# A change to a kernel

A Trainium2 kernel in raw Bass. Each change is traced through the code before it is run; then its result is given, and at the end why.

## The inputs

From the reference program:

~~~python
kernel_name = 'mk_flamingo_gated_d1_seqx_r2_4f3292'
~~~

The reference program's inputs, by name, type and shape:

~~~text
x: float32 [4, 1024, 1024]
ctx_2048: float32 [4, 1024, 1024]
g_xattn: float32 [1]
g_ffn: float32 [1]
L0_xattn_w: float32 [1024]
L0_xattn_u: float32 [1024]
L0_ffn_W0: float32 [4096, 1024]
L0_ffn_bias0: float32 [4096]
L0_ffn_W1: float32 [1024, 4096]
L0_ffn_bias1: float32 [1024]
~~~

## The kernel

This version passes the check below. Parts that the changes do not touch are left out, as marked.

~~~python
from contextlib import ExitStack
import numpy as np
import concourse.bass as bass
from concourse import mybir
ALU = mybir.AluOpType
ACT = mybir.ActivationFunctionType
F32 = mybir.dt.float32
F16 = mybir.dt.float16
P = 128
B, L, H, N = 4, 1024, 1024, 4096
CB = H // P
TILES = L // P
HALF = 512
HT = HALF // P
UNITS = 2 * CB
NB = N // P
Q = 4
STEPS = NB // Q
GROUPS1 = 2 * NB
GROUPS = GROUPS1 + 2 * CB
SLOTS = 4 * NB
BANKS = 3
RING1, RING2 = 5, 3
EPS = 1e-5
W_SCALE = 1024.0
U_MAX = 88.0
SEED = 1e-30
QUARTER = HALF // 2
FIRST = 3 * CB
LAST = FIRST + (B - 1) * UNITS
def chunk(n):
    ch, c = divmod(n, CB)
    if ch < 2:
        return 0, 0, QUARTER * ch, QUARTER, c
    return (ch - 1) // 2, (ch - 1) % 2, 0, HALF, c
LAG = 25
EARLY = ([(0, nb) for nb in range(LAG)] + [(1, nb) for nb in range(12)] +
         [x for j in range(NB - LAG) for x in ((0, LAG + j), (1, 12 + 2 * j), (1, 13 + 2 * j))] +
         [(1, nb) for nb in range(12 + 2 * (NB - LAG), NB)])
AT = {x: i for i, x in enumerate(EARLY)}
EXTRA = len(EARLY) - NB
UNIT_SLOT = {}
ADD_SLOT = {}
LN1_SLOT = {}
MEAN_SLOT = {}
VAR_AFTER, DEV_AFTER, SCALE_AFTER = 6, 8, 11
KEY_SLOT = {}
SECOND, THIRD = LAG - 3, len(EARLY) - 3
def place_front():
    for i, (k, a) in enumerate(((1, 4), (1, 7), (1, 9), (1, 11), (7, 14), (7, 16), (12, 18), (12, 21))):
        UNIT_SLOT[CB + i], ADD_SLOT[CB + i] = k, a
    for i, (k, a) in enumerate(((31, 35), (32, 40), (36, 44), (40, 48), (45, 53), (49, 56), (52, 58), (56, 60))):
        UNIT_SLOT[2 * CB + i], ADD_SLOT[2 * CB + i] = k, a
    at = EXTRA
    for i, k in enumerate((43, 46, 49, 52, 56, 59, 62, 66, 69, 72, 76, 79, 82, 85, 89, 92)):
        UNIT_SLOT[FIRST + i] = at + k
    for i in range(HT):
        LN1_SLOT[2 * HT + i] = at + 33 + i
        LN1_SLOT[3 * HT + i] = at + 52 + 2 * i
    for h in range(2):
        MEAN_SLOT[2 + h] = at + 98 + 13 * h
    for i in range(HT):
        LN1_SLOT[2 * TILES + i] = at + 112 + 2 * i
    for b in (1, 2):
        at, n, T = EXTRA + SLOTS * b, FIRST + UNITS * b, TILES * (b + 1)
        for i, k in enumerate((1, 4, 8, 12, 16, 20, 24, 28, 37, 40, 44, 48, 52, 56, 60, 64)):
            UNIT_SLOT[n + i] = at + k
        for i in range(HT):
            LN1_SLOT[T + HT + i] = at + 20 + 2 * i
            if b + 2 < B:
                LN1_SLOT[T + TILES + i] = at + 112 + 2 * i
        for h in range(2):
            MEAN_SLOT[2 * (b + 1) + h] = at + 72 + 18 * h
    for n in range(FIRST, LAST):
        KEY_SLOT[n] = UNIT_SLOT[n] - 2 if (n - FIRST) % UNITS == 0 else UNIT_SLOT[n - 1]
        ADD_SLOT[n] = UNIT_SLOT[n] + 3
place_front()
def at_slots(slot_of):
    return {k: [n for n in slot_of if slot_of[n] == k] for k in set(slot_of.values())}
UNITS_AT, KEYS_AT, ADDS_AT = at_slots(UNIT_SLOT), at_slots(KEY_SLOT), at_slots(ADD_SLOT)
LN1_AT = {k: T for T, k in LN1_SLOT.items()}
MEAN_AT = {k: half for half, k in MEAN_SLOT.items()}
VAR_AT = {k + VAR_AFTER: half for half, k in MEAN_SLOT.items()}
DEV_AT = {k + DEV_AFTER: half for half, k in MEAN_SLOT.items()}
CENTRE_AT = {k + 1 + i: (half, i) for half, k in MEAN_SLOT.items() for i in range(CB // 2)}
SCALE_AT = {k + SCALE_AFTER + i: (half, i) for half, k in MEAN_SLOT.items() for i in range(CB // 2)}
WITH_UNIT = ((0,), (1,), (2,), (3, 4), (5,), (6,), (7,), (8,))
BEHIND = (9, 10, 11)
PREP_SLOT = {12 + j: s for j, s in enumerate((0, 1, 3, 5, 7, 9, 10, 12, 14, 16, 18, 19, 21))}
PREP_SLOT.update({LAG + j: s for j, s in enumerate((33, 35, 37, 40, 43, 46, 49))})
PREP_AT = {k: g for g, k in PREP_SLOT.items()}
STORE_ORDER = (0, 1, 2, 3, 6, 8, 9, 7, 10, 11, 12, 13, 14, 4, 5, 24, 16, 17, 18, 19, 20, 21, 22, 23, 15, 25, 26,
               27, 28, 29, 30, 31)
STORE_POS = {g: i for i, g in enumerate(STORE_ORDER)}
STORE_POS.update({g: g for g in range(NB, 2 * NB)})
STORE_AT = {3 + 19 * i // 10: g for i, g in enumerate(STORE_ORDER)}
def group_of(b, k):
    if k < GROUPS1:
        return EXTRA + GROUPS * b + k
    return EXTRA + GROUPS * b + GROUPS1 + (k - GROUPS1) // Q if k % Q == Q - 1 else None
def ring_slot(g):
    if g < NB:
        return g % RING1, g // RING1
    slot = (g - NB) % RING2
    return slot, (g - NB) // RING2 + len(range(slot, NB, RING1))
def build(nc, x, xT, vT, consts, wrow, w0, w1, out):
    x2_dram = nc.dram_tensor("x2_dram", (B, CB, P, 2, HALF), F32).ap()
    x2_view = x2_dram.rearrange("b (h c) p u t -> b c u p h t", h=2)
    norms_dram = nc.dram_tensor("norms_dram", (2 * B, HT, P, 2), F32).ap()
    var_dram = nc.dram_tensor("var_dram", (2 * B, 2, HALF), F32).ap()
    parts_dram = nc.dram_tensor("parts_dram", (2 * STEPS, P, 2 * Q * 1024), F16).ap()
    with ExitStack() as ctx:
        def sb(name, shape, dt=F32):
            return ctx.enter_context(nc.sbuf_tensor(name, shape, dt))
        def ps(name, shape, dt=F32):
            return ctx.enter_context(nc.psum_tensor(name, shape, dt))
        def sem(name):
            return ctx.enter_context(nc.semaphore(name))
        def sems(name, n=2):
            return [sem(f"{name}{i}") for i in range(n)]
        share = sb("share", [P, P])
        ident, ident16 = sb("ident", [P, P]), sb("ident16", [P, P], F16)
        small = sb("small", [P, 2 + 3 * CB + NB + B * CB])
        gates, w_, u_ = small[:, 0:2], small[:, 2:2 + CB], small[:, 2 + CB:2 + 2 * CB]
        b0, b1 = small[:, 2 + 2 * CB:2 + 2 * CB + NB], small[:, 2 + 2 * CB + NB:2 + 3 * CB + NB]
        v0 = small[:, 2 + 3 * CB + NB:].rearrange("p (b c) -> p b c", b=B)
        tg = sb("tg", [P, 2])
        power, negt = sb("power", [P, 1]), sb("negt", [P, TILES])
        wn, decay = sb("wn", [P, CB]), sb("decay", [P, CB])
        wp, uu, bonus, shift = sb("wp", [P, CB]), sb("uu", [P, CB]), sb("bonus", [P, CB]), sb("shift", [P, 2, CB])
        grow = sb("grow", [P, H])
# ... lines 132 to 141 left out
        V = sb("V", [P, 2, HALF])
        V4 = V[:, :, :].rearrange("p k (i t) -> p (k i) t", i=2)
        scans = sb("scans", [P, 4 * 2 * (QUARTER + 1)])
        S = scans[:, 0:4 * (HALF + 1)].rearrange("p (j k t) -> p j k t", j=2, k=2)
# ... lines 146 to 148 left out
        XT = sb("XT", [P, CB, L], F16)
        DT = sb("DT", [P, NB, L], F16)
        stage = sb("stage", [P, RING2, 1024])
        W = sb("W", [P, 2, 2, Q, 1024], F16)
# ... lines 153 to 157 left out
        acc = [accs[:, i, :] for i in range(BANKS)]
        front = [ps(f"front{i}", [P, 2, HALF]) for i in range(2)]
        back = ps("back", [P, CB, P], F16)
        s_const, s_wrow = sem("s_const"), sem("s_wrow")
        s_pool0, s_dve0, s_act0 = (sem(f"s_{n}") for n in ("pool0", "dve0", "act0"))
        x_landed, v4_landed, v_landed = sems("x_landed", HT), sems("v4_landed", 4), sems("v_landed")
        xT_landed = sems("xT_landed", 8)
# ... lines 165 to 170 left out
        kc_done, ks_done, k_ready = sem("kc_done"), sem("ks_done"), sem("k_ready")
        kt_done, e_ready, y_done, x2_done = (sem(n) for n in ("kt_done", "e_ready", "y_done", "x2_done"))
        seeded, ev_done, q_done, p_done, den_done, num_done, rec_done, saved = (
            sem(n) for n in ("seeded", "ev_done", "q_done", "p_done", "den_done", "num_done", "rec_done", "saved"))
        x2t_done, xt_done, xt_copied = sem("x2t_done"), sem("xt_done"), sem("xt_copied")
        sum_done, mean_done, centred, squared, added, var_done, dev_ready, dev_done, scaled = (
            sem(n) for n in ("sum_done", "mean_done", "centred", "squared", "added", "var_done", "dev_ready",
# ... lines 178 to 183 left out
        def unit_banks(n):
            if n >= 2 * CB:
                pair = front[n % 2]
                return pair[:, 0, :], pair[:, 1, :]
            bank = front[n % 4 // 2 if n >= CB else 0][:, n % 2, :]
            return bank[:, 0:QUARTER], bank[:, QUARTER:]
        def scan_of(n):
            return S4[:, n % 4, :, :] if n < 2 * CB else S[:, n % 2, :, :]
        def token_banks(T):
            if T == 0:
                return accs[:, 0:2, :]
            return front[(1, 0, 1)[T - 1] if T < HT else T % 2][:, :, :]
        def normalised(engine, T):
            if T in (0, 4, 6):
                engine.wait_ge(xh0_ready, {0: 1, 4: 2, 6: 3}[T])
            else:
                engine.wait_ge(xh_ready, {1: 1, 2: 2, 3: 3, 5: 4, 7: 5}[T])
        def channel_bank(T):
            return acc[2].bitcast(F16).rearrange("p (c t) -> p c t", c=CB) if T == 1 else back[:, :, :]
        def piece(g, part):
            if g >= NB:
                return W[:, (g // Q) % 2, part, g % Q:g % Q + 1, :]
            i = g if g < LAG else 8 + g - LAG
            if i < 4:
                return X2h[:, CB + 2 * i + part:CB + 2 * i + part + 1, :]
            if i < 6:
                at = 4 * (i - 4) + 2 * part
                return XT[:, at:at + 2, HALF:]
            if 8 <= i < 16:
                return W[:, (i - 8) // Q, part, i % Q:i % Q + 1, :]
            if 16 <= i < 24:
                at = 4 * (i - 16) + 2 * part
                return DT[:, at:at + 2, HALF:]
            at = 8 * {6: 1, 7: 2, 24: 3}[i] + 4 * part
            return DT[:, at:at + 4, QUARTER:HALF]
        def piece_block(g, part, c):
            ap = piece(g, part)
            per = CB // ap.shape[1]
            return ap[:, c // per, P * (c % per):P * (c % per + 1)]
        def stored(engine, g):
            engine.wait_ge(w_stored[STORE_POS[g] % 8], 32 * (STORE_POS[g] // 8 + 1))
        def parts_to_w(engine, s):
            engine.dma_start(W[:, s % 2, :, :, :].rearrange("p a q n -> p (a q n)"), parts_dram[s])\
                .then_inc(w_landed[s % 2], 16)
        @block.sync
        def _(sp):
            def load_x(T):
                half, slot = T // HT, T % HT if T < TILES else T % 2
                if HT <= T < TILES + 2:
                    sp.wait_ge(kt_done, CB * (1 if T < HT + 2 else 2 if T < TILES else 3))
                if T >= TILES + 2:
                    sp.wait_ge(bn_done[0], 2 * (T - 1))
                sp.dma_start(xin[:, slot, :], x[T]).then_inc(x_landed[slot], 16)
            def store_norms(T):
                sp.wait_ge(rstd_done[0], T + 1)
                sp.dma_start(norms_dram[T // HT, T % HT], mv[:, 0, T % 2, :]).then_inc(norms_stored[T % 2], 16)
            def load_norms(half):
                for i in range(2):
                    sp.wait_ge(norms_stored[i], 16 * (half - 1) * HT // 2)
                if half >= 4:
                    sp.wait_ge(k_ready, CB * (half - 3))
                else:
                    sp.wait_ge(kt_done, FIRST)
                row = norms_dram[half:half + 1].rearrange("o a p k -> o (a p k)")
                sp.dma_start(xin[:, 2 + half % 2, :], row.to_broadcast([P, 2 * HALF])).then_inc(norms_landed[half % 2], 16)
            def load_v(n):
                b, h, off, w, c = chunk(n)
                if n < 2 * CB:
                    if n >= 4:
                        sp.wait_ge(ev_done, n - 3)
                    sp.dma_start(V4[:, n % 4, :], vT[b, c][:, off:off + w]).then_inc(v4_landed[n % 4], 16)
                else:
                    sp.wait_ge(ev_done, max(n - 1, 2 * CB))
                    sp.dma_start(V[:, n % 2, :], vT[b, CB * h + c]).then_inc(v_landed[n % 2], 16)
# ... lines 258 to 272 left out
            def store_x2(n):
                b, h, _, _, c = chunk(n)
                i = CB * h + c
                sp.wait_ge(x2_done, n + 1)
                sp.dma_start(x2_dram[b, i // 2], X2[:, i - 1:i + 1, :]).then_inc(x2_stored[b % 2], 16)
            def load_piece(g):
                slot, n = ring_slot(g)
                if n:
                    sp.wait_ge(lo_done, NB if g < NB + RING2 and g >= NB else g - (RING1 if g < NB else RING2) + 1)
                src = w0[g] if g < NB else w1[g - NB]
                sp.dma_start(ring[slot], src).then_inc(wst_landed[slot], 16)
            def store_piece(g):
                pos = STORE_POS[g]
                sp.wait_ge(lo_done, g + 1)
                if pos >= 8:
                    sp.wait_ge(w_stored[pos % 8], 32 * (pos // 8))
                to = parts_dram[g // Q].rearrange("p (a q n) -> p a q n", a=2, q=Q)[:, :, g % Q, :]
                hi, lo = piece(g, 0), piece(g, 1)
                for part, ap in enumerate((hi, lo)):
                    sp.dma_start(to[:, part, :].rearrange("p (k n) -> p k n", k=ap.shape[1]), ap)\
                        .then_inc(w_stored[pos % 8], 16)
            def load_parts(s, groups):
                sp.wait_ge(mm_done, groups)
                parts_to_w(sp, s)
            def load_xo(b, s):
                if b or s >= 2:
                    sp.wait_ge(out_stored[s % 2], 16 * (HT * b + s // 2))
                sp.wait_ge(x2_stored[b % 2], 16 * CB * (b // 2 + 1))
                if b == 0 and s < 2:
                    sp.wait_ge(lo_done, NB)
                sp.dma_start(xo[:, s % 2, :].rearrange("p (h t) -> p h t", h=2), x2_view[b, s // 2, s % 2])\
                    .then_inc(xo_landed[s % 2], 16)
            def store_out(b, s):
                sp.wait_ge(out_added, 2 * CB * b + 2 * (s + 1))
                sp.dma_start(out[b, s], xo[:, s % 2, :]).then_inc(out_stored[s % 2], 16)
            load_x(0)
            sp.dma_start(grow[:, :], wrow).then_inc(s_wrow, 16)
            load_x(1)
            for n in range(2):
                load_v(n)
            for g in range(RING1):
                load_piece(g)
            for n in range(2, 4):
                load_v(n)
            for n in range(4):
                load_xT(n)
            for T in range(2, HT):
                load_x(T)
            for n in range(4, CB):
                load_xT(n)
            for n in range(CB):
                load_v(n + 4)
                for g in WITH_UNIT[n]:
                    load_piece(g + RING1)
                if n >= 2:
                    load_xT(n + 6)
            for g in BEHIND:
                load_piece(g + RING1)
            for b in range(B):
                for k in range(0 if b else -EXTRA, SLOTS):
                    K = EXTRA + SLOTS * b + k
# ... lines 334 to 337 left out
                    if b == 0:
                        if k == NB - Q + 1:
                            for g in range(Q):
                                stored(sp, g)
                                stored(sp, LAG + g)
                            load_parts(0, AT[1, LAG + Q - 1] + 1)
                        if k == NB + 2 * Q:
                            for g in range(NB, NB + RING2):
                                load_piece(g)
                        g = None
                        if GROUPS1 - Q < k <= GROUPS1:
                            g = NB + k - GROUPS1 + Q - 1
                        elif GROUPS1 < k <= SLOTS - 2 * Q and (k - GROUPS1 - 1) % (2 * Q) < Q:
                            g = NB + Q * ((k - GROUPS1 - 1) // (2 * Q) + 1) + (k - GROUPS1 - 1) % (2 * Q)
                        if g is not None:
# ... lines 353 to 377 left out
                    if K - 1 in LN1_AT and LN1_AT[K - 1] >= TILES:
                        T = LN1_AT[K - 1]
# ... lines 380 to 427 left out
        def _(pool):
# ... lines 429 to 439 left out
            def seed(n):
                b, h, off, _, c = chunk(n)
                if h or off:
                    pool.wait_ge(saved, CB * (b + n // CB - 1 if b == 0 else b + 1) + c + 1)
                nc.gpsimd.tensor_copy(scan_of(n)[:, :, 0], state[:, c, :] if h or off else seeds[:, b, c, :])\
                    .then_inc(seeded, 1)
            def rstd_of(i, T):
                pool.wait_ge(ve_done[i], T + 1)
                to = mv[:, 0, T % 2, 1:2] if i == 0 and T >= TILES else rstd[:, i, T % 2, 1:2]
                nc.gpsimd.tensor_tensor(to, rstd[:, i, T % 2, 0:1], power[:, :], ALU.pow)\
                    .then_inc(rstd_done[i], 1)
            def residual(n):
                b, h, off, w, c = chunk(n)
                p, y = scan_of(n)[:, 0, 0:w], scan_of(n)[:, 1, 0:w]
                pool.wait_ge(y_done, n + 1)
                if b == 0:
                    pool.wait_ge(num_done, n + 1)
                    nc.gpsimd.tensor_tensor(y, p, y, ALU.mult).then_inc(yq_done, 1)
                    pool.wait_ge(yq_done, n + 1)
                pool.wait_ge(xT_landed[n % 8], 16 * (n // 8 + 1))
                slot = X2[:, CB * h + c, off:off + w]
                nc.gpsimd.tensor_tensor(slot, slot, y, ALU.add).then_inc(x2_done, 1)
                half = 2 * b + h
                if n >= FIRST and c:
                    pool.wait_ge(x2_done, n + 1)
                    if c == 1 and half >= 4:
                        pool.wait_ge(scaled, CB * (half - 3))
                    if c > 1:
                        pool.wait_ge(sum_done, (CB - 1) * (half - 2) + c - 1)
                    nc.gpsimd.tensor_tensor(total[:, half % 2, :], X2[:, CB * h + c - 1, :] if c == 1 else
                                            total[:, half % 2, :], slot, ALU.add).then_inc(sum_done, 1)
                if h == 0:
                    if n >= CB:
                        pool.wait_ge(seeded, n + 1 if b == 0 else n - CB + 1)
                    nc.gpsimd.tensor_copy(state[:, c, :], scan_of(n)[:, :, w]).then_inc(saved, 1)
                follows = {2 * CB - 4: None, 2 * CB - 3: 2 * CB, 2 * CB - 2: None, 2 * CB - 1: 2 * CB + 1}.get(
                    n, n + 4 if n < 2 * CB else n + 2)
                if follows is not None and follows < LAST:
                    pool.wait_ge(x2_done, n + 1)
                    seed(follows)
            def lo_piece(g):
                pool.wait_ge(ws_done, g + 1)
                hi, lo = piece(g, 0), piece(g, 1)
                staged = ring[ring_slot(g)[0]].rearrange("p (k n) -> p k n", k=hi.shape[1])
                nc.gpsimd.tensor_tensor(lo, staged, hi, ALU.subtract).then_inc(lo_done, 1)
            def deviation(half):
                pool.wait_ge(var_landed, 16 * (half - 1))
                if half > 2:
                    pool.wait_ge(dev_stored, 16 * (half - 2))
                nc.gpsimd.tensor_tensor(tokens[:, 1, :], tokens[:, 0, :], power[:, :].to_broadcast([P, HT]), ALU.pow)\
                    .then_inc(dev_done, 1)
            rstd_of(0, 0)
            pool.wait_ge(s_const, 16)
            nc.gpsimd.tensor_tensor(seeds[:, :, :, 0], seeds[:, :, :, 1], v0, ALU.mult).then_inc(s_pool0, 1)
            pool.wait_ge(s_pool0, 8)
            pool.wait_ge(s_act0, 1)
            nc.gpsimd.tensor_tensor(seeds[:, :, :, 0], seeds[:, :, :, 0],
                                    tg[:, 0:1].to_broadcast([P, B * CB]).rearrange("p (b c) -> p b c", b=B),
                                    ALU.mult).then_inc(s_pool0, 1)
            pool.wait_ge(s_pool0, 9)
            rstd_of(0, 1)
            for n in range(4):
                seed(n)
            for n in range(CB):
                if n < CB - 1:
                    for g in WITH_UNIT[n]:
                        lo_piece(g)
                residual(n)
            rstd_of(0, 2)
            rstd_of(1, 0)
            rstd_of(1, 1)
            rstd_of(0, 3)
            for g in WITH_UNIT[CB - 1] + BEHIND:
                lo_piece(g)
            for b in range(B):
                for k in range(0 if b else -EXTRA, SLOTS):
                    K = EXTRA + SLOTS * b + k
                    if K == SECOND:
                        rstd_of(0, 4)
                        rstd_of(1, 2)
                        rstd_of(1, 3)
                        for T in range(5, 8):
                            rstd_of(0, T)
                    if K == THIRD:
                        for T in range(4, 8):
                            rstd_of(1, T)
                    if K + 1 in LN1_AT:
                        rstd_of(0, LN1_AT[K + 1])
                    if K == LN1_SLOT[TILES]:
                        pool.wait_ge(xn_ready, TILES)
                        nc.gpsimd.iota(ramp, [[-1, HALF]], base=0, channel_multiplier=0,
                                       allow_small_or_imprecise_dtypes=True).then_inc(ramp_ready, 1)
                    for n in ADDS_AT.get(K, ()):
                        residual(n)
                    if K in DEV_AT:
                        deviation(DEV_AT[K])
                    if K in PREP_AT:
                        lo_piece(PREP_AT[K])
                    if b == 0 and GROUPS1 - Q <= k < GROUPS1:
                        lo_piece(NB + k - GROUPS1 + Q)
                    if b == 0 and GROUPS1 <= k < SLOTS - 2 * Q and k % (2 * Q) < Q:
                        lo_piece(NB + Q * ((k - GROUPS1) // (2 * Q) + 1) + k % Q)
        @block.scalar
        def _(act):
            act.dma_start(small[:, :], consts).then_inc(s_const, 16)
            act.wait_ge(s_const, 16)
            nc.scalar.activation(tg[:, :], gates, ACT.Tanh).then_inc(s_act0, 1)
            act.wait_ge(s_wrow, 16)
            nc.scalar.activation(grow[:, :], grow[:, :], ACT.Relu).then_inc(s_act0, 1)
            NORM_AT = {SECOND + 3: 4, SECOND + 5: 5, SECOND + 6: 6, SECOND + 8: 7}
            def norm_x(T):
                act.wait_ge(offset_done, T + 1)
                row = xin[:, T % HT, :]
                nc.scalar.activation(row, row, ACT.Identity, bias=offset[:, T:T + 1],
                                     scale=rstd[:, 0, T % 2, 1:2]).then_inc(xn_done, 1)
            def exps(n):
                b, h, _, _, c = chunk(n)
                if b == 0:
                    act.wait_ge(kt_done, n + 1)
                else:
                    act.wait_ge(k_ready, n - FIRST + 1)
                if n == 0:
                    act.wait_ge(s_dve0, 6)
                lack = 1 if b and h else 0
                bank = unit_banks(n)[0]
                nc.scalar.activation(bank, bank, ACT.Exp, bias=shift[:, lack, c:c + 1]).then_inc(e_ready, 1)
            def norm_x2(T):
                act.wait_ge(offset2_done, {0: 1, 4: 2, 6: 3}[T])
                if T:
                    act.wait_ge(xt_done, T - 1)
                nc.scalar.activation(xhs[T % 2], token_banks(T).rearrange("p h c -> p (h c)"), ACT.Identity,
                                     bias=offset2[:, :], scale=rstd[:, 1, T % 2, 1:2]).then_inc(xh0_ready, 1)
            def copy_xt(T):
                act.wait_ge(xt_done, T + 1)
                if T == HT:
                    stored(act, 4)
                    stored(act, 5)
                nc.scalar.activation(XT[:, :, P * T:P * (T + 1)], channel_bank(T), ACT.Copy).then_inc(xt_copied, 1)
            def square(half, c):
                act.wait_ge(centred, CB * (half - 2) + c + 1)
                if half > 2 or c >= 2:
                    act.wait_ge(added, CB * (half - 2) + c - 1)
                nc.scalar.activation(front[1][:, c % 2, :], X2[:, CB * (half % 2) + c, :], ACT.Square)\
                    .then_inc(squared, 1)
            def load_parts(s, groups):
                act.wait_ge(mm_done, groups)
                parts_to_w(act, s)
            def hi_piece(g):
                s = g // Q
                slot, n = ring_slot(g)
                act.wait_ge(wst_landed[slot], 16 * (n + 1))
                if LAG <= g < NB:
                    act.wait_ge(mm_done, AT[1, g - LAG + 8] + 1)
                    stored(act, g - LAG + 8)
                elif s >= STEPS:
                    v = s - STEPS
                    act.wait_ge(mm_done, EXTRA + (GROUPS1 - Q * (2 - v) + Q if v < 2 else GROUPS1 + 2 * (v - 1)))
                    if v >= 2:
                        stored(act, g - 2 * Q)
                hi = piece(g, 0)
                staged = ring[slot].rearrange("p (k n) -> p k n", k=hi.shape[1])
                nc.scalar.activation(hi, staged, ACT.Copy, scale=W_SCALE).then_inc(hi_done, 1)
                act.wait_ge(hi_done, g + 1)
                nc.scalar.activation(ring[slot], ring[slot], ACT.Copy, scale=W_SCALE).then_inc(ws_done, 1)
            def gelu_early(m):
                quarter, nb = EARLY[m]
                act.wait_ge(mm_done, m + 1)
                if quarter and nb in (8, 16, 24):
                    stored(act, {8: 6, 16: 7, 24: 24}[nb])
                nc.scalar.activation(DT[:, nb, QUARTER * quarter:QUARTER * (quarter + 1)],
                                     acc[m % BANKS][:, 0:QUARTER], ACT.Gelu,
                                     bias=b0[:, nb:nb + 1], scale=1.0 / W_SCALE).then_inc(acc_drained, 1)
            def gelu(b, k):
                m = EXTRA + GROUPS * b + k
                half, nb = divmod(k, NB) if b == 0 else (k % 2, k // 2)
                act.wait_ge(mm_done, m + 1)
                nc.scalar.activation(DT[:, nb, HALF * half:HALF * (half + 1)], acc[m % BANKS], ACT.Gelu,
                                     bias=b0[:, nb:nb + 1], scale=1.0 / W_SCALE).then_inc(acc_drained, 1)
            def round_e(b, g):
                m = EXTRA + GROUPS * b + GROUPS1 + g
                act.wait_ge(mm_done, m + 1)
                if b or g >= 2:
                    act.wait_ge(out_added, 2 * CB * b + g - 1)
                nc.scalar.activation(e16[:, g % 2, :], acc[m % BANKS], ACT.Identity,
                                     bias=b1[:, g // 2:g // 2 + 1], scale=1.0 / W_SCALE).then_inc(acc_drained, 1)
            norm_x(0)
            act.wait_ge(s_dve0, 2)
            nc.scalar.activation(decay[:, :], wn[:, :], ACT.Exp).then_inc(s_act0, 1)
            act.wait_ge(s_dve0, 4)
            nc.scalar.activation(bonus[:, :], uu[:, :], ACT.Exp).then_inc(s_act0, 1)
            norm_x(1)
            for n in range(CB):
                exps(n)
                for g in WITH_UNIT[n]:
                    hi_piece(g)
            hi_piece(BEHIND[0])
            norm_x(2)
            norm_x2(0)
            norm_x(3)
            copy_xt(0)
            copy_xt(1)
            for g in BEHIND[1:]:
                hi_piece(g)
            for b in range(B):
                for k in range(0 if b else -EXTRA, SLOTS):
                    K = EXTRA + SLOTS * b + k
                    if (b, k) in ((0, NB), (1, 0)):
                        for slot in range(8):
                            act.wait_ge(w_stored[slot], 32 * (NB // 8) * (b + 1))
                    if b == 0 and NB <= k < 2 * NB - Q and k % Q == 0:
                        load_parts((k - NB) // Q + 1, EXTRA + k)
                    if b and k % (2 * Q) == 0 and not (b == B - 1 and k == SLOTS - 2 * Q):
                        load_parts((k // (2 * Q) + 1) % (2 * STEPS),
                                   EXTRA + GROUPS * b if k == 0 else group_of(b, k - 1) + 1)
                    for n in UNITS_AT.get(K, ()):
                        exps(n)
                    if K in (SECOND + 2, SECOND + 3):
                        copy_xt(K - SECOND)
                    if K in NORM_AT:
                        norm_x(NORM_AT[K])
                    for T in {THIRD + 1: (4,), THIRD + 2: (5,), THIRD + 3: (6, 7)}.get(K, ()):
                        copy_xt(T)
                    if K in (THIRD, THIRD + 1):
# ... lines 663 to 667 left out
                    if K < len(EARLY):
                        gelu_early(K)
                    elif k < GROUPS1:
                        gelu(b, k)
                    elif k % Q == Q - 1:
                        round_e(b, (k - GROUPS1) // Q)
                    if K in PREP_AT:
                        hi_piece(PREP_AT[K])
                    if b == 0 and GROUPS1 - Q - 1 <= k < GROUPS1 - 1:
                        hi_piece(NB + k - GROUPS1 + Q + 1)
                    if b == 0 and GROUPS1 - 1 <= k < SLOTS - 2 * Q - 1 and (k + 1) % (2 * Q) < Q:
                        hi_piece(NB + Q * ((k + 1 - GROUPS1) // (2 * Q) + 1) + (k + 1) % Q)
        @block.vector
        def _(dve):
            def stats_of(i, T, halves):
                for h in range(2):
                    nc.vector.bn_stats(stats[:, i, h, :], halves[h]).then_inc(bn_done[i], 1)
            def moments(i, T):
                dve.wait_ge(bn_done[i], 2 * T + 2)
                if i == 0 and T >= TILES + 2:
                    dve.wait_ge(norms_stored[T % 2], 16 * ((T - TILES) // 2))
                elif i == 0 and T >= 2:
                    dve.wait_ge(xn_done, T - 1)
# ... lines 691 to 697 left out
            def sums_x(T):
                slot = T % HT if T < TILES else T % 2
                dve.wait_ge(x_landed[slot], 16 * (T // HT + 1) if T < TILES else 16 * ((T - TILES) // 2 + 3))
                if T >= 1:
                    dve.wait_ge(mv_done[0], T)
                stats_of(0, T, [xin[:, slot, 0:HALF], xin[:, slot, HALF:H]])
            def stats_x(T):
                sums_x(T)
                moments(0, T)
            def offset_x(T):
                dve.wait_ge(rstd_done[0], T + 1)
                nc.vector.tensor_scalar(offset[:, T:T + 1], mv[:, 0, T % 2, 0:1], rstd[:, 0, T % 2, 1:2], -1.0,
                                        ALU.mult, ALU.mult).then_inc(offset_done, 1)
            def lessen_x(T):
                row = xin[:, T % HT, :]
                dve.wait_ge(xn_done, T + 1)
                if T == 0:
                    dve.wait_ge(s_act0, 2)
                nc.vector.scalar_tensor_tensor(row, grow[:, :], negt[:, T % TILES:T % TILES + 1], row,
                                               ALU.mult, ALU.add).then_inc(xn_ready, 1)
            def sums_x2(T):
                dve.wait_ge(x2t_done, T + 1)
                if T >= 1:
                    dve.wait_ge(mv_done[1], T)
                rows = token_banks(T)
                stats_of(1, T, [rows[:, 0, :], rows[:, 1, :]])
            def stats_x2(T):
                sums_x2(T)
                moments(1, T)
            def offset_x2(T):
                dve.wait_ge(rstd_done[1], T + 1)
                if T > HT:
                    normalised(dve, T - 2)
                nc.vector.tensor_scalar(offset2[:, :], mv[:, 1, T % 2, 0:1], rstd[:, 1, T % 2, 1:2], -1.0,
                                        ALU.mult, ALU.mult).then_inc(offset2_done, 1)
            def norm_x2(T):
                dve.wait_ge(rstd_done[1], T + 1)
                if T >= 2:
                    dve.wait_ge(xt_done, T - 1)
                nc.vector.tensor_scalar(xhs[T % 2], token_banks(T).rearrange("p h c -> p (h c)"),
                                        mv[:, 1, T % 2, 0:1], rstd[:, 1, T % 2, 1:2],
                                        ALU.subtract, ALU.mult).then_inc(xh_ready, 1)
            def keys(n):
                b, h, _, _, c = chunk(n)
                half, i = 2 * b + h, CB * h + c
                E = unit_banks(n)[0]
                m, r = norms[half % 2][:, :, 0], norms[half % 2][:, :, 1]
                if i == 0:
                    if b == 1:
                        normalised(dve, TILES - 2)
                        normalised(dve, TILES - 1)
                    else:
                        dve.wait_ge(dev_ready, 2 * (b - 1))
                    dve.wait_ge(ramp_ready, 1)
                else:
                    dve.wait_ge(y_done, n - 1)
                dve.wait_ge(xT_landed[n % 8], 16 * (n // 8 + 1))
                dve.wait_ge(norms_landed[half % 2], 16 * (half // 2))
                at = n - FIRST + 1
                nc.vector.tensor_tensor(E, X2[:, i, :], m, ALU.subtract).then_inc(kc_done, 1)
                dve.wait_ge(kc_done, at)
                nc.vector.tensor_tensor(E, E, r, ALU.mult).then_inc(ks_done, 1)
                dve.wait_ge(ks_done, at)
                nc.vector.scalar_tensor_tensor(E, ramp, wp[:, c:c + 1], E, ALU.mult, ALU.add).then_inc(k_ready, 1)
            def unit(n):
                j, w, c = n % 2, chunk(n)[3], n % CB
                E, EV = unit_banks(n)
# ... lines 765 to 794 left out
            def centre(half, c):
                b = half // 2
                slot = X2[:, CB * (half % 2) + c, :]
                if c == 0:
                    dve.wait_ge(mean_done, half - 1)
                    dve.wait_ge(x2_stored[b % 2], 16 * CB * (b // 2 + 1))
                nc.vector.tensor_tensor(slot, slot, front[0][:, 0, :], ALU.subtract).then_inc(centred, 1)
            def add_square(half, c):
                dve.wait_ge(squared, CB * (half - 2) + c + 1)
                if c == 0:
                    if half > 2:
                        dve.wait_ge(var_done, half - 2)
                    nc.vector.tensor_copy(squares, front[1][:, 0, :]).then_inc(added, 1)
                else:
                    dve.wait_ge(added, CB * (half - 2) + c)
                    nc.vector.tensor_tensor(squares, squares, front[1][:, c % 2, :], ALU.add).then_inc(added, 1)
            def variance(half):
                dve.wait_ge(var_done, half - 1)
                nc.vector.tensor_scalar(total[:, half % 2, :], front[0][:, 1, :], EPS, None, ALU.add)\
                    .then_inc(dev_ready, 1)
            def scale(half, c):
                b, h = divmod(half, 2)
                if c == 0:
                    dve.wait_ge(dev_landed, 16 * (half - 1))
                    dve.wait_ge(mm_done, EXTRA + GROUPS * (b - 1) + GROUPS1)
                nc.vector.tensor_tensor(XT[:, c, HALF * h:HALF * (h + 1)], X2[:, CB * h + c, :],
                                        total[:, h, :], ALU.mult).then_inc(scaled, 1)
            def add_out(b, g):
                s, half = divmod(g, 2)
                dve.wait_ge(acc_drained, EXTRA + GROUPS * b + GROUPS1 + g + 1)
                dve.wait_ge(xo_landed[s % 2], 16 * (HT * b + s // 2 + 1))
                o = xo[:, s % 2, HALF * half:HALF * (half + 1)]
                nc.vector.scalar_tensor_tensor(o, e16[:, half, :], tg[:, 1:2], o, ALU.mult, ALU.add)\
                    .then_inc(out_added, 1)
            stats_x(0)
            sums_x(1)
            offset_x(0)
            moments(0, 1)
            dve.wait_ge(s_const, 16)
            nc.vector.tensor_scalar(wp[:, :], w_, 0.0, None, ALU.max).then_inc(s_dve0, 1)
            nc.vector.tensor_scalar(wn[:, :], w_, 0.0, None, ALU.min).then_inc(s_dve0, 1)
            dve.wait_ge(s_dve0, 2)
            nc.vector.tensor_tensor(uu[:, :], u_, wp[:, :], ALU.add).then_inc(s_dve0, 1)
            offset_x(1)
            dve.wait_ge(s_dve0, 3)
            nc.vector.tensor_scalar(uu[:, :], uu[:, :], U_MAX, None, ALU.min).then_inc(s_dve0, 1)
            dve.wait_ge(s_pool0, 7)
            lessen_x(0)
            dve.wait_ge(s_dve0, 4)
            nc.vector.tensor_scalar(shift[:, 0, :], uu[:, :], 0.0, -0.5, ALU.max, ALU.mult).then_inc(s_dve0, 1)
            dve.wait_ge(s_dve0, 5)
            nc.vector.scalar_tensor_tensor(shift[:, 1, :], wp[:, :], float(-HALF), shift[:, 0, :],
                                           ALU.mult, ALU.add).then_inc(s_dve0, 1)
            lessen_x(1)
            dve.wait_ge(s_act0, 4)
            for n in range(CB):
                unit(n)
            stats_x(2)
            stats_x2(0)
            sums_x2(1)
            offset_x2(0)
            moments(1, 1)
            offset_x(2)
            norm_x2(1)
            stats_x(3)
            lessen_x(2)
            offset_x(3)
            lessen_x(3)
            for b in range(B):
                for k in range(0 if b else -EXTRA, SLOTS):
                    K = EXTRA + SLOTS * b + k
                    if K == SECOND:
                        stats_x(4)
                        stats_x2(2)
                        stats_x2(3)
                        norm_x2(2)
                        offset_x(4)
                        norm_x2(3)
                        for T in range(5, 8):
                            stats_x(T)
                            offset_x(T)
                            lessen_x(T - 1)
                        lessen_x(7)
                    if K == THIRD:
                        for T in (4, 6):
                            stats_x2(T)
                            sums_x2(T + 1)
                            offset_x2(T)
                            moments(1, T + 1)
                            norm_x2(T + 1)
                    if K + 1 in LN1_AT:
                        stats_x(LN1_AT[K + 1])
                    for n in KEYS_AT.get(K, ()):
                        keys(n)
                    for n in UNITS_AT.get(K, ()):
                        unit(n)
                    if K in CENTRE_AT:
# ... lines 892 to 908 left out
        def _(pe):
            def transpose_piece(n, T):
                c, j = n % CB, T % 2 if n < 2 * CB else T % HT
                bank = unit_banks(n)[0]
                return nc.tensor.transpose(bank[:, P * j:P * (j + 1)], xin[:, T % HT, P * c:P * (c + 1)], ident[:, :])
            def unit(n):
                ch, c = divmod(n, CB)
                tiles = ((0, 1), (2, 3), range(HT, TILES))[ch]
                if c == 0:
                    pe.wait_ge(xn_ready, tiles[-1] + 1)
                if ch == 1 and c in (2, 3):
                    normalised(pe, 1)
                elif ch == 1 and c >= 4:
                    pe.wait_ge(y_done, n - 3)
                elif ch == 2 and c < 2:
                    normalised(pe, 2 + c)
                else:
                    pe.wait_ge(y_done, n - 1)
                for T in tiles:
                    mm = transpose_piece(n, T)
                mm.then_inc(kt_done, 1)
            def token_piece(T, c):
                return nc.tensor.transpose(token_banks(T)[:, c // HT, P * (c % HT):P * (c % HT + 1)],
                                           X2[:, CB * (T // HT) + c, P * (T % HT):P * (T % HT + 1)], ident[:, :])
            def tokens_x2(T):
                ready = (2 if T < HT else 3) * CB
                pe.wait_ge(x2_done, ready)
                pe.wait_ge(y_done, ready)
                normalised(pe, T - 2)
                for c in range(CB):
                    mm = token_piece(T, c)
                mm.then_inc(x2t_done, 1)
            def channels_x2(T):
                normalised(pe, T)
                if T > 1:
                    pe.wait_ge(xt_copied, T)
                for c in range(CB):
                    mm = nc.tensor.transpose(channel_bank(T)[:, c, :], xhs[T % 2][:, P * c:P * (c + 1)], ident16[:, :])
                mm.then_inc(xt_done, 1)
            def means(half):
                pe.wait_ge(sum_done, (CB - 1) * (half - 1))
                pe.wait_ge(y_done, FIRST + UNITS * (half // 2))
                if half % 2:
                    pe.wait_ge(dev_ready, half - 2)
                nc.tensor.matmul(front[0][:, 0, :], share[:, :], total[:, half % 2, :], start=True, stop=True)\
                    .then_inc(mean_done, 1)
            def variances(half):
                pe.wait_ge(added, CB * (half - 1))
                nc.tensor.matmul(front[0][:, 1, :], share[:, :], squares, start=True, stop=True)\
                    .then_inc(var_done, 1)
            def group_early(m):
                quarter, nb = EARLY[m]
                pe.wait_ge(lo_done, nb + 1)
                if m >= BANKS:
                    pe.wait_ge(acc_drained, m - BANKS + 1)
                for c in range(CB):
                    for part in range(2):
                        mm = nc.tensor.matmul(acc[m % BANKS][:, 0:QUARTER], piece_block(nb, part, c),
                                              XT[:, c, QUARTER * quarter:QUARTER * (quarter + 1)],
                                              start=(c == 0 and part == 0), stop=(c == CB - 1 and part == 1))
                mm.then_inc(mm_done, 1)
            def group1(b, k):
                m = EXTRA + GROUPS * b + k
                if b == 0:
                    half, nb = divmod(k, NB)
                    if nb % Q == 0:
                        pe.wait_ge(w_landed[(nb // Q) % 2], 16 * (nb // Q // 2 + 1))
                else:
                    nb, half = divmod(k, 2)
                    if k % (2 * Q) == 0:
                        pe.wait_ge(w_landed[(nb // Q) % 2], 16 * (Q + CB * (b - 1) + nb // Q // 2 + 1))
                if m >= BANKS:
                    pe.wait_ge(acc_drained, m - BANKS + 1)
                for c in range(CB):
                    for part in range(2):
# ... lines 984 to 987 left out
            def quarter2(b, k):
# ... lines 989 to 991 left out
                if b == 0 and half == 0:
                    pe.wait_ge(lo_done, NB + Q * s + q + 1)
                if b and half == 0 and q == 0:
                    pe.wait_ge(w_landed[s % 2], 16 * (Q + CB * (b - 1) + Q + s // 2 + 1))
                if q == 0:
                    pe.wait_ge(acc_drained, m - BANKS + 1)
                if g == 0 and q == Q - 1:
                    pe.wait_ge(acc_drained, EXTRA + GROUPS * b + GROUPS1)
                for c in range(CB):
                    nb = CB * q + c
# ... lines 1002 to 1005 left out
                if q == Q - 1:
                    mm.then_inc(mm_done, 1)
            pe.wait_ge(s_pool0, 7)
            for T in range(2):
                pe.wait_ge(xn_ready, T + 1)
                for n in range(2):
                    mm = transpose_piece(n, T)
                    if T == 1:
                        mm.then_inc(kt_done, 1)
            for n in range(2, CB + 2):
                if n < CB:
                    unit(n)
                c = n - 2
                pe.wait_ge(x2_done, c + 1)
                for T in range(2):
                    mm = token_piece(T, c)
# ... lines 1022 to 1025 left out
            for b in range(B):
                for k in range(0 if b else -EXTRA, SLOTS):
                    K = EXTRA + SLOTS * b + k
# ... lines 1029 to 1049 left out
                    if k == 0 and b:
                        pe.wait_ge(scaled, UNITS * b)
                    if K in (0, LAG, len(EARLY)):
                        pe.wait_ge(xt_copied, {0: 2, LAG: HT, len(EARLY): TILES}[K])
                    if K < len(EARLY):
                        group_early(K)
# ... lines 1056 to 1059 left out
def kernel(x, ctx_2048, g_xattn, g_ffn, L0_xattn_w, L0_xattn_u, L0_ffn_W0, L0_ffn_bias0, L0_ffn_W1,
# ... lines 1061 to 1063 left out
    def blocks(v, n):
        return np.asarray(v).reshape(n, P).T
    def units(v):
        return np.asarray(v).reshape(B, 2, HALF, CB, P).transpose(0, 1, 3, 4, 2).reshape(B, UNITS, P, HALF)
# ... lines 1068 to 1082 left out
    args = {n: nc.dram_tensor(f"{n}_in", a.shape, mybir.dt.from_np(a.dtype), kind="ExternalInput").ap()
            for n, a in arrays.items()}
    out = nc.dram_tensor("out", (B, CB, P, L), F32, kind="ExternalOutput").ap()
# ... lines 1086 to 1089 left out
~~~

## The check

Each version is built for the chip and then run in the instruction-level simulator with its race detector on. The run must end, and the outputs must be finite and agree with the reference within bounds. A version can fail by a data race, a semaphore race, a deadlock, NaN or inf, wrong values, a read of memory that it has not written, or a refusal by the build. The simulator fills memory that was never written with NaN and refuses most reads of bytes that still belong to an earlier tile.

## Change 1, to the kernel above

~~~diff
--- before.py
+++ after.py
@@ -47,9 +47,9 @@
 KEY_SLOT = {}
 SECOND, THIRD = LAG - 3, len(EARLY) - 3
 def place_front():
-    for i, (k, a) in enumerate(((1, 4), (1, 7), (1, 9), (1, 11), (7, 14), (7, 16), (12, 18), (12, 21))):
+    for i, (k, a) in enumerate(((2, 5), (2, 7), (2, 10), (2, 12), (8, 14), (8, 16), (13, 19), (13, 21))):
         UNIT_SLOT[CB + i], ADD_SLOT[CB + i] = k, a
-    for i, (k, a) in enumerate(((31, 35), (32, 40), (36, 44), (40, 48), (45, 53), (49, 56), (52, 58), (56, 60))):
+    for i, (k, a) in enumerate(((31, 36), (32, 40), (36, 44), (40, 48), (45, 53), (49, 57), (53, 59), (57, 60))):
         UNIT_SLOT[2 * CB + i], ADD_SLOT[2 * CB + i] = k, a
     at = EXTRA
     for i, k in enumerate((43, 46, 49, 52, 56, 59, 62, 66, 69, 72, 76, 79, 82, 85, 89, 92)):
@@ -86,7 +86,7 @@
 SCALE_AT = {k + SCALE_AFTER + i: (half, i) for half, k in MEAN_SLOT.items() for i in range(CB // 2)}
 WITH_UNIT = ((0,), (1,), (2,), (3, 4), (5,), (6,), (7,), (8,))
 BEHIND = (9, 10, 11)
-PREP_SLOT = {12 + j: s for j, s in enumerate((0, 1, 3, 5, 7, 9, 10, 12, 14, 16, 18, 19, 21))}
+PREP_SLOT = {12 + j: s for j, s in enumerate((0, 2, 4, 6, 8, 10, 12, 14, 16, 17, 19, 21, 22))}
 PREP_SLOT.update({LAG + j: s for j, s in enumerate((33, 35, 37, 40, 43, 46, 49))})
 PREP_AT = {k: g for g, k in PREP_SLOT.items()}
 STORE_ORDER = (0, 1, 2, 3, 6, 8, 9, 7, 10, 11, 12, 13, 14, 4, 5, 24, 16, 17, 18, 19, 20, 21, 22, 23, 15, 25, 26,
@@ -199,7 +199,8 @@
             else:
                 engine.wait_ge(xh_ready, {1: 1, 2: 2, 3: 3, 5: 4, 7: 5}[T])
         def channel_bank(T):
-            return acc[2].bitcast(F16).rearrange("p (c t) -> p c t", c=CB) if T == 1 else back[:, :, :]
+            bank = {1: acc[2], 7: front[0][:, 0, :]}.get(T)
+            return back[:, :, :] if bank is None else bank.bitcast(F16).rearrange("p (c t) -> p c t", c=CB)
         def piece(g, part):
             if g >= NB:
                 return W[:, (g // Q) % 2, part, g % Q:g % Q + 1, :]
@@ -306,8 +307,8 @@
                 sp.wait_ge(out_added, 2 * CB * b + 2 * (s + 1))
                 sp.dma_start(out[b, s], xo[:, s % 2, :]).then_inc(out_stored[s % 2], 16)
             load_x(0)
+            load_x(1)
             sp.dma_start(grow[:, :], wrow).then_inc(s_wrow, 16)
-            load_x(1)
             for n in range(2):
                 load_v(n)
             for g in range(RING1):
@@ -501,15 +502,15 @@
             for n in range(4):
                 seed(n)
             for n in range(CB):
-                if n < CB - 1:
-                    for g in WITH_UNIT[n]:
-                        lo_piece(g)
+                for g in WITH_UNIT[n]:
+                    lo_piece(g)
                 residual(n)
             rstd_of(0, 2)
             rstd_of(1, 0)
             rstd_of(1, 1)
+            lo_piece(BEHIND[0])
             rstd_of(0, 3)
-            for g in WITH_UNIT[CB - 1] + BEHIND:
+            for g in BEHIND[1:]:
                 lo_piece(g)
             for b in range(B):
                 for k in range(0 if b else -EXTRA, SLOTS):
@@ -518,6 +519,7 @@
                         rstd_of(0, 4)
                         rstd_of(1, 2)
                         rstd_of(1, 3)
+                    if K == LAG:
                         for T in range(5, 8):
                             rstd_of(0, T)
                     if K == THIRD:
@@ -544,8 +546,6 @@
             act.dma_start(small[:, :], consts).then_inc(s_const, 16)
             act.wait_ge(s_const, 16)
             nc.scalar.activation(tg[:, :], gates, ACT.Tanh).then_inc(s_act0, 1)
-            act.wait_ge(s_wrow, 16)
-            nc.scalar.activation(grow[:, :], grow[:, :], ACT.Relu).then_inc(s_act0, 1)
             NORM_AT = {SECOND + 3: 4, SECOND + 5: 5, SECOND + 6: 6, SECOND + 8: 7}
             def norm_x(T):
                 act.wait_ge(offset_done, T + 1)
@@ -623,6 +623,8 @@
                 nc.scalar.activation(e16[:, g % 2, :], acc[m % BANKS], ACT.Identity,
                                      bias=b1[:, g // 2:g // 2 + 1], scale=1.0 / W_SCALE).then_inc(acc_drained, 1)
             norm_x(0)
+            act.wait_ge(s_wrow, 16)
+            nc.scalar.activation(grow[:, :], grow[:, :], ACT.Relu).then_inc(s_act0, 1)
             act.wait_ge(s_dve0, 2)
             nc.scalar.activation(decay[:, :], wn[:, :], ACT.Exp).then_inc(s_act0, 1)
             act.wait_ge(s_dve0, 4)
@@ -632,14 +634,13 @@
                 exps(n)
                 for g in WITH_UNIT[n]:
                     hi_piece(g)
-            hi_piece(BEHIND[0])
-            norm_x(2)
+            for g in BEHIND:
+                hi_piece(g)
             norm_x2(0)
-            norm_x(3)
             copy_xt(0)
             copy_xt(1)
-            for g in BEHIND[1:]:
-                hi_piece(g)
+            norm_x(2)
+            norm_x(3)
             for b in range(B):
                 for k in range(0 if b else -EXTRA, SLOTS):
                     K = EXTRA + SLOTS * b + k
@@ -857,8 +858,8 @@
             offset_x(2)
             norm_x2(1)
             stats_x(3)
+            offset_x(3)
             lessen_x(2)
-            offset_x(3)
             lessen_x(3)
             for b in range(B):
                 for k in range(0 if b else -EXTRA, SLOTS):
@@ -872,8 +873,8 @@
                         norm_x2(3)
                         for T in range(5, 8):
                             stats_x(T)
+                            lessen_x(T - 1)
                             offset_x(T)
-                            lessen_x(T - 1)
                         lessen_x(7)
                     if K == THIRD:
                         for T in (4, 6):
@@ -940,7 +941,9 @@
                 mm.then_inc(x2t_done, 1)
             def channels_x2(T):
                 normalised(pe, T)
-                if T > 1:
+                if T == 7:
+                    normalised(pe, 6)
+                elif T > 1:
                     pe.wait_ge(xt_copied, T)
                 for c in range(CB):
                     mm = nc.tensor.transpose(channel_bank(T)[:, c, :], xhs[T % 2][:, P * c:P * (c + 1)], ident16[:, :])
~~~

### Trace

1. Hunks in order.
- `place_front`: `UNIT_SLOT`/`ADD_SLOT` of units 8..23 move by a slot or so.
- `PREP_SLOT`: pieces 12..24 now sit at slots 0,2,...,21,22.
- `channel_bank(7)` becomes `front[0][:, 0, :]` as F16 instead of `back`.
- SP: `load_x(1)` goes before the `wrow` DMA.
- Pool prologue: `lo_piece(8)` goes before `residual(7)`; `lo_piece(9)` goes before `rstd_of(0, 3)`.
- Pool loop: `rstd_of(0, 5..7)` moves from `K == SECOND` (22) to `K == LAG` (25).
- ACT: the Relu on `grow` (`s_wrow`, `s_act0`) moves behind `norm_x(0)`.
- ACT prologue: pieces 9..11, `norm_x2(0)`, `copy_xt(0)`, `copy_xt(1)`, `norm_x(2)`, `norm_x(3)`.
- DVE prologue: `offset_x(3)` goes before `lessen_x(2)`.
- DVE at `SECOND`: `lessen_x(T - 1)` goes before `offset_x(T)`.
- PE `channels_x2(7)`: `normalised(pe, 6)` replaces the `xt_copied` wait.

2. Constants. `EARLY` has 25 + 12 + 21 + 6 = 64 entries, so `EXTRA` = 32, `SECOND` = 22, `THIRD` = 61. `NORM_AT` = {25: 4, 27: 5, 28: 6, 30: 7}.

3. Relu move. ACT order of `s_act0` increments is still Tanh 1, Relu 2, `decay` 3, `bonus` 4. `lessen_x(0)` waits `s_act0 >= 2` before reading `grow`. `norm_x(0)` needs `offset_done >= 1`, from `offset_x(0)`, which DVE issues before `lessen_x(0)`. The SP swap touches separate semaphores, `x_landed[1]` and `s_wrow`. No cycle here.

4. Prologue cycle? ACT `hi_piece(9..11)` needs `wst_landed`; `load_piece(11)` has slot 1, n = 2, and waits `lo_done >= 11 - 5 + 1 = 7`, from pieces Pool handles inside its unit loop. Pool `lo_piece(8)` needs `ws_done >= 9` from ACT's `hi_piece(8)` after `exps(7)`, whose wait is `kt_done >= 8`; PE `unit(7)` waits `y_done >= 6`, not on `residual(7)`. `norm_x2(0)` needs `offset2_done >= 1`: DVE `offset_x2(0)` needs `rstd_of(1, 0)`, which Pool issues before `lo_piece(9)`. DVE `stats_x(3)` runs `moments(0, 3)`, waiting `xn_done >= 2`, already met by `norm_x(1)`. `offset_x(3)` needs `rstd_of(0, 3)`, behind `lo_piece(9)`, whose `ws_done >= 10` ACT gave earlier. `copy_xt(1)` needs `xt_done >= 2`, so `xh_ready >= 1` from DVE `norm_x2(1)`, which precedes `lessen_x(2)`. The late `norm_x(2)` therefore blocks nothing that ACT itself waits for.

5. Does `rstd[:, 0, 1, :]` get overwritten before `norm_x(1)` reads it? `rstd_of(0, 3)` waits `ve_done[0] >= 4`, which comes behind the `xn_done >= 2` wait in `moments(0, 3)`; the rest of `moments` is left out. That printed wait covers the reader.

6. The loop around slots 22 to 25. DVE at K = 22 issues `stats_x(4)`, `stats_x2(2)`, `stats_x2(3)`, `norm_x2(2)`, `offset_x(4)`, `norm_x2(3)`, then for T = 5: `stats_x(5)` (`xn_done >= 4`, prologue), `lessen_x(4)` (`xn_done >= 5`), `offset_x(5)` (`rstd_done[0] >= 6`). Can ACT reach `norm_x(4)` at K = 25? It passes `gelu_early(22..24)` first, and each needs `group_early(m)` with `lo_done >= m + 1`. Piece 22 is prepared at slot 19, piece 23 at slot 21, piece 24 at slot 22.

7. Piece 24. ACT at K = 22 runs `gelu_early(22)` then `hi_piece(24)`; its load waits `lo_done >= 20`, met at slot 14. Pool at K = 22 issues `rstd_of(0, 4)`, `rstd_of(1, 2)`, `rstd_of(1, 3)`, then `lo_piece(24)`. These three need only DVE work ahead of `lessen_x(4)`. Had `rstd_of(0, 6)` stayed at 22, it would need `xn_done >= 5`, and `lo_piece(24)` behind it would close a cycle; the move to K = 25 removes it. At K = 25 Pool gives `rstd_done[0] = 6` from `stats_x(5)`. ACT `norm_x(4)` needs `offset_done >= 5`, given. Then `offset_x(5)`, `stats_x(6)` (`xn_done >= 5`), `lessen_x(5)` waits for `norm_x(5)` at K = 27, which needs `offset_done >= 6`, given, and `gelu_early(25, 26)`, needing `xt_copied >= 4` from `copy_xt(2, 3)` at K = 24, 25. `offset_x(6)` feeds `norm_x(6)` at 28; `offset_x(7)` follows `lessen_x(6)` and feeds `norm_x(7)` at 30. The chain runs forward. The SP slots of `load_x(4..7)` are left out; their printed waits `kt_done >= 8` and `>= 16` concern units 8..15, placed at slots 2..13.

8. Unit and add slots. Units 8..11 at slot 2, 12 and 13 at 8, 14 and 15 at 13. Seeds come from `residual(n)` with `follows = n + 4`: unit 12 needs `residual(8)` at 5, unit 13 `residual(9)` at 7, unit 14 `residual(10)` at 10, unit 15 `residual(11)` at 12; each precedes its unit. `residual(13)` at 16 seeds 16, `residual(15)` at 21 seeds 17. Then n + 2: adds at 36, 40, 44, 48, 53, 57 seed units at 36, 40, 45, 49, 53, 57. Equal slots are on different engines, and `residual(n)` waits only on `y_done >= n + 1`. Order of `x2_done` and `lo_done` increments stays ascending in n and g. The DVE `unit` body is partly left out.

9. New operand. `front[0][:, 0, :]` is 512 fp32, one bank; as F16 it is 1024 elements, `[P, 8, 128]`, the form of `acc[2]`. The writer is a PE transpose of F16 data with unit step and runs of 128, the aligned-pair case the Trainium skill's page "PSUM — Partial Sum Buffer" gives as landing correctly. All eight c blocks are written before `xt_done` reaches 8, which `copy_xt(7)` awaits.

10. Earlier users of that bank. `token_banks(6)` is `front[0]`. Its readers: DVE `stats_x2(6)` and ACT `norm_x2(6)`. The latter waits `offset2_done >= 3`, from `offset_x2(6)`, behind `rstd_done[1] >= 7` and the statistics. `normalised(pe, 6)` waits `xh0_ready >= 3`, the increment of that activation. Both readers are finished before the transpose writes. `back` is untouched by T = 7, so the lost `xt_copied >= 7` wait protects nothing there.

11. Later users. After `copy_xt(7)` at K = 64, who writes `front[0]`? `unit_banks(24)` is `front[0]`, E = `[:, 0, :]`, written by DVE `keys(24)` at `KEY_SLOT` = 32 + 43 - 2 = 73: `nc.vector.tensor_tensor(E, X2[:, i, :], m, ALU.subtract)`. `chunk(24)` gives b = 1, h = 0, c = 0, so i = 0. Its waits: `xh0_ready >= 3`, `xh_ready >= 5`, `ramp_ready`, `xT_landed[0] >= 64`, `norms_landed[0] >= 16`. None names `xt_done` or `xt_copied`.

12. Is there an indirect order? `xh_ready = 5` is what releases `channels_x2(7)`, so it precedes the PE write. `ramp_ready` follows `xn_ready >= 8`, from slot 30. `load_norms(2)` waits `norms_stored` and `kt_done >= 24`, earlier than slot 61. `norms_stored` follows `rstd_done[0]` for T = 8..11 at slots 65..68, a DVE/Pool/SP chain: `load_x(8)` waits `kt_done >= 24`, `load_x(10)` waits `bn_done[0]`. DVE slots 62..73 print no wait on `mm_done` or `acc_drained` (`add_out` belongs to k >= 64, K >= 96). Pool has no `lo_piece` between slot 49 and K = 92. SP's `load_parts(0, AT[1, 28] + 1)` waits `mm_done >= 49`, since `EARLY[46..51]` are (1, 26..31): correction, the three blocks give 25 + 12 + 21 = 58, so (1, 28) is index 60 and the wait is `mm_done >= 61` at k = 29, K = 61. That covers PE through group 60 only. The PE slot of `channels_x2(7)`, `load_xT` and other SP slot lines are left out. On printed lines, the first edge behind `copy_xt(7)` is `pe.wait_ge(xt_copied, TILES)` at K = 64, and nothing printed carries a `mm_done >= 65` to DVE before `keys(24)`.

13. Weighing. No deadlock follows from steps 4, 7 and 8. The one open fault: DVE's write of `front[0][:, 0, :]` in `keys(24)` against PE's transposes for T = 7 and ACT's read in `copy_xt(7)`, with no printed semaphore between them. Timing may keep values right, but the pair is unordered, so the detector is expected to report a data race on that PSUM bank. An unseen SP wait ahead of the loads for sequence 1 could order it.

Verdict before the run: it fails with a data race (chance of passing: 36 in 100).

### Result

The version failed with a data race.

~~~text
PsumBankConflict: PSUM bank conflict (core 0): DVE WRITE(front0) and the earlier PE WRITE(front0) both use PSUM bank 3, partitions 0-31, and nothing orders them: the earlier instruction is PE instruction #1216 and engine DVE is only synchronized with PE instructions through #1184.
Prior Instruction I-7476 :  PE Matmult out=[dt.float16@front0_set+896:[[2048, 128], [1, 128]]] in=[dt.float16@ident16_set:[[128, 128], [1, 128]], dt.float16@total_set+896:[[2048, 128], [1, 128]]] start_tensor_calc=True stop_tensor_calc=True is_transpose=True tile_size=(128, 128) tile_position=(0, 0)  update:S[xt_done]++1
Current Instruction I-4267 : DVE TensorTensor wait:S[norms_landed0]>=16 out=[dt.float32@front0_set:[[1024, 128], [1, 512]]] in=[dt.float32@X2_set:[[8192, 128], [1, 512]], dt.float32@xin_set+2048:[[4096, 128], [2, 512]]] op=AluOpType.subtract  update:S[kc_done]++1
~~~

## Trying a fix

Steps 11 to 13 found this: I-7476 is block c = 7 of `channels_x2(7)`, and I-4267 is the first write of `keys(24)`. DVE needs `xt_copied >= 8` there; `xt_done` alone would order PE's write but leave ACT's read in `copy_xt(7)` open.

~~~diff
--- before.py
+++ after.py
@@ -748,4 +748,5 @@
                         normalised(dve, TILES - 2)
                         normalised(dve, TILES - 1)
+                        dve.wait_ge(xt_copied, TILES)
                     else:
                         dve.wait_ge(dev_ready, 2 * (b - 1))
~~~

The eighth `xt_copied` increment follows `copy_xt(7)`, which itself waits for `xt_done >= 8`, so both the PE write and the ACT read precede `keys(24)`. No deadlock is expected: ACT gives the count at K = 64, PE already needs it there, and DVE asks at K = 73. A fault that the conflict hid, in left-out lines or in the shifted slots, is the remaining risk. Chance of passing: 88 in 100.

The patched version passed the check.

The run confirms that the added wait orders `keys(24)` and that no second fault hid behind the conflict; the patched version was not run on a chip. It cures the fault. It gives up the overlap of `keys(24)` with `copy_xt(7)` and keeps every hunk of the change. Returning T = 7 to `back`, with its `xt_copied` wait, would also mend it, but drops that part of the change.

## Why change 1 failed

The deciding rule stands in the message and in the Trainium skill's page "PSUM — Partial Sum Buffer": two engines on one bank and quadrant must be ordered by semaphore. Before the change T = 7 used `back`, and `xh0_ready >= 3` covered the last reader of `front[0]`. On a chip only timing separates the pair (not run); an overlap raises `PSUM_COLLISION`, and an early subtract would overwrite data `copy_xt(7)` has yet to read.

The trace in hindsight. The forecast was right, and step 11 decided it. Step 12 first said "`mm_done >= 49`"; (1, 28) is index 60, so the value is 61, as the step corrected itself. Step 12 rested on left-out SP lines, `load_xT` and the PE slot of `channels_x2(7)`; the message settles that none of them orders DVE behind that transpose. Steps 5, 7 and 8 leaned on left-out parts of `moments`, the SP slots and DVE `unit`; the patched version adds one wait in `keys` alone, so their conclusions hold in the simulator. Three details were false without changing the outcome. Step 7 tied `kt_done >= 8` to units 8..15, but units 0..7 of the prologue meet it. Step 8 said `residual(n)` waits only on `y_done >= n + 1`, but it also waits on `xT_landed` and, depending on the unit, on `num_done`, `yq_done`, `x2_done`, `seeded`, `scaled` and `sum_done`, and on `saved` inside `seed`. Step 12 put `rstd_done[0]` for T = 8..11 at slots 65..68, but Pool issues `rstd_of(0, T)` one slot ahead of `LN1_SLOT`, at 64..67.

To carry over. When a change moves a PE output into a PSUM bank that another stage already uses, find the next engine to write that bank as well as the previous users, and check that it is ordered, directly or through other waits, behind the new write and the last reader of the new data. A count that merely releases the new write does not give that order.
